# A change to a kernel

A Trainium2 kernel in Tile for eight cores. Each change is traced through the code before it is run; then its result is given, and at the end why.

## The inputs

From the reference program:

~~~python
kernel_name = 'mk_decoder_preln_d1_seqx_r8_2ab441'
~~~

The reference program's inputs, by name, type and shape, before any split over the cores:

~~~text
x: bfloat16 [4, 256, 128]
ctx_1024: bfloat16 [4, 256, 128]
L0_attn_W_qkv: bfloat16 [3072, 128]
L0_attn_b_qkv: bfloat16 [3072]
L0_attn_W_o: bfloat16 [128, 1024]
L0_attn_b_o: bfloat16 [128]
L0_xattn_Wq: bfloat16 [128, 128]
L0_xattn_bq: bfloat16 [128]
L0_xattn_Wk: bfloat16 [128, 128]
L0_xattn_bk: bfloat16 [128]
L0_xattn_Wv: bfloat16 [128, 128]
L0_xattn_bv: bfloat16 [128]
L0_xattn_Wo: bfloat16 [128, 128]
L0_xattn_bo: bfloat16 [128]
L0_ffn_Wr: bfloat16 [128, 8]
L0_ffn_br: bfloat16 [8]
L0_ffn_W1: bfloat16 [8, 128, 512]
L0_ffn_b1: bfloat16 [8, 512]
L0_ffn_W2: bfloat16 [8, 512, 128]
L0_ffn_b2: bfloat16 [8, 128]
~~~

## The kernel

This version passes the check below.

~~~python
import concourse.tile as tile, concourse.bass as bass
from concourse import mybir
from concourse.replica_groups import get_cc_xor_peer_info
BF = mybir.dt.bfloat16
F32 = mybir.dt.float32
A = mybir.ActivationFunctionType
AX = mybir.AxisListType
ALU = mybir.AluOpType
EPS_RMS = 1.1920929e-07
EPS_LN = 1e-05
ET = mybir.EngineType
I32 = mybir.dt.int32
DEN_LO, DEN_HI = 1.0e-25, 1.0e25
def input_shard_spec():
    return {
        "x": (("core_a", "core_b"), None, None),
        "ctx_1024": (("core_a", "core_b"), None, None),
        "L0_attn_W_qkv": ("hbm", None),
        "L0_attn_b_qkv": ("hbm",),
        "L0_attn_W_o": (None, "hbm"),
    }
def kernel(tc, ins, outs):
    nc = tc.nc
    out = outs[0]
    G = [list(range(8))]
    PE, DVE, ACT, POOL, SP = nc.tensor, nc.vector, nc.scalar, nc.gpsimd, nc.sync
    with tc.sbuf_pool(name="sb", bufs=1) as sb, tc.psum_pool(name="pp", bufs=7) as pp, tc.psum_pool(name="pw", bufs=1) as pw, \
            tc.manual_schedule(engines={ET.PE, ET.DVE, ET.Activation, ET.Pool, ET.SP}):
        def S(name, shape, dt=BF):
            return sb.tile(shape, dt, name=name)
        def bank():
            return pp.tile([128, 512], F32, name="bank")
        def bankb():
            return pp.tile([128, 1024], BF, name="bankb", tag="bank")
        def row(ap):
            return ap.rearrange("(o n) -> o n", o=1)
        def col(ap):
            return ap.rearrange("(p o) -> p o", o=1)
        xt = S("xt", [128, 2, 128])
        wqkv = S("wqkv", [128, 4, 3, 128])
        bq4 = S("bq4", [128, 128, 3])
        ctx = S("ctx", [128, 2, 128])
        wo = S("wo", [128, 4, 128])
        xw = {n: S("x" + n, [128, 128]) for n in ("Wk", "Wv", "Wq", "Wo")}
        xbc = {n: S("x" + n, [128, 1]) for n in ("bq", "bk", "bv")}
        xbo = S("xbo", [1, 128])
        xo = S("xo", [128, 128])
        bo = S("bo", [128, 128])
        wr = S("wr", [128, 8])
        br = S("br", [1, 8])
        b1c = S("b1c", [128, 128])
        b2 = S("b2", [8, 128])
        w1 = S("w1", [128, 8, 512])
        w2 = S("w2", [128, 8, 4, 128])
        zb = S("zb", [128, 512])
        DVE.memset(zb[:], 0.0)
        POOL.memset(bq4[:], 0.0)
        SP.dma_start(out=xt[:], in_=ins["x"][0].rearrange("(b p) d -> p b d", p=128))
        SP.dma_start(out=wqkv[:], in_=ins["L0_attn_W_qkv"].rearrange("(g p c) d -> p g c d", p=128, c=3))
        ACT.dma_start(out=bq4[0:4], in_=ins["L0_attn_b_qkv"].rearrange("(g p c) -> g p c", p=128, c=3))
        ACT.preload_act_table_set("natural_log_exp_and_others")
        ACT.dma_start(out=xbc["bk"][:], in_=col(ins["L0_xattn_bk"]))
        SP.dma_start(out=ctx[:], in_=ins["ctx_1024"][0].rearrange("(b p) d -> p b d", p=128))
        SP.dma_start(out=xw["Wk"][:], in_=ins["L0_xattn_Wk"][:, :])
        SP.dma_start(out=wo[:], in_=ins["L0_attn_W_o"].rearrange("o (g p) -> o g p", p=128))
        SP.dma_start(out=xw["Wv"][:], in_=ins["L0_xattn_Wv"][:, :])
        SP.dma_start(out=b1c[:, 0:32].rearrange("p (e c) -> p e c", c=4), in_=ins["L0_ffn_b1"].rearrange("e (p c) -> p e c", c=4))
        pid = SP.partition_id()
        SP.dma_start(out=xo[:], in_=ins["x"][0].rearrange("(p t) d -> p t d", t=2)[:, bass.ds(pid % 2, 1), :].rearrange("p t d -> p (t d)"))
        SP.dma_start(out=bo[:], in_=ins["L0_attn_b_o"][:].partition_broadcast(128))
        SP.dma_start(out=xbc["bv"][:], in_=col(ins["L0_xattn_bv"]))
        SP.dma_start(out=xbo[:], in_=row(ins["L0_xattn_bo"]))
        SP.dma_start(out=xw["Wo"][:], in_=ins["L0_xattn_Wo"][:, :])
        SP.dma_start(out=xw["Wq"][:], in_=ins["L0_xattn_Wq"][:, :])
        SP.dma_start(out=xbc["bq"][:], in_=col(ins["L0_xattn_bq"]))
        SP.dma_start(out=b2[:], in_=ins["L0_ffn_b2"][:, :])
        SP.dma_start(out=wr[:], in_=ins["L0_ffn_Wr"][:, :])
        SP.dma_start(out=br[:], in_=row(ins["L0_ffn_br"]))
        scratch = pw.tile([128, 512], F32, name="scratch")
        def warm(n, cols=512):
            for _ in range(n):
                PE.matmul(scratch[:, 0:cols], lhsT=zb[:, 0:128], rhs=zb[:, 0:cols], start=True, stop=True)
        mk0 = S("mk0", [128, 2, 256])
        DVE.memset(mk0[:], 0.0)
        epsr = S("epsr", [128, 2], F32)
        POOL.memset(epsr[:, 0:1], EPS_RMS * EPS_LN)
        POOL.memset(epsr[:, 1:2], EPS_LN)
        idf = S("idf", [128, 128], F32)
        POOL.memset(idf[:], 0.0)
        POOL.affine_select(out=idf[:], in_=idf[:], compare_op=ALU.not_equal, fill=1.0, base=0, pattern=[[-1, 128]], channel_multiplier=1)
        idb = S("idb", [128, 128])
        POOL.affine_select(out=mk0[:, :, 0:128], in_=mk0[:, :, 0:128], compare_op=ALU.is_ge, fill=-1.0e30, base=0, pattern=[[0, 2], [1, 128]], channel_multiplier=-1)
        onec = S("onec", [128, 1], F32)
        DVE.memset(onec[:], 1.0)
        ones = S("ones", [1, 128])
        DVE.memset(ones[:], 1.0)
        onesf = S("onesf", [1, 128], F32)
        DVE.memset(onesf[:], 1.0)
        V9 = S("V9", [128, 2, 16, 9])
        DVE.memset(V9[:, :, :, 8:9], 1.0)
        DVE.tensor_copy(idb[:], idf[:])
        pidv = DVE.partition_id()
        POOL.memset(b1c[:, 32:128], 0.0)
        hm = S("hm", [128, 16], F32)
        POOL.memset(hm[:], 1.0)
        POOL.affine_select(out=hm[:], in_=hm[:], compare_op=ALU.is_ge, fill=0.0, base=0, pattern=[[-8, 16]], channel_multiplier=1)
        POOL.affine_select(out=hm[:], in_=hm[:], compare_op=ALU.is_ge, fill=0.0, base=7, pattern=[[8, 16]], channel_multiplier=-1)
        hm4 = S("hm4", [128, 4], F32)
        bkf = S("bkf", [128, 1], F32)
        bqxf = S("bqxf", [128, 1], F32)
        POOL.tensor_copy(bkf[:], xbc["bk"][:])
        POOL.dma_start(out=w1[:], in_=ins["L0_ffn_W1"].rearrange("e d h -> d e h"))
        POOL.dma_start(out=w2[:], in_=ins["L0_ffn_W2"].rearrange("e (p c) d -> p e c d", c=4))
        xb = S("xb", [128, 128], F32)
        POOL.tensor_add(xb[:], xo[:], bo[:])
        def check_rows(d, name):
            n = d.shape[-1]
            c1 = S(name + "c", [128, n], F32)
            c2 = S(name + "d", [128, n], F32)
            cnt = S(name + "n", [128, 1], F32)
            DVE.tensor_scalar(c1[:], d, DEN_LO, None, op0=ALU.is_ge)
            DVE.scalar_tensor_tensor(c2[:], d, DEN_HI, c1[:], op0=ALU.is_le, op1=ALU.mult, accum_out=cnt[:])
            return cnt
        def check_sum(cnt):
            p = bank()
            PE.matmul(p[0:1, 0:1], lhsT=cnt[:], rhs=onec[:], start=True, stop=True)
            return p
        def check_flag(p, n, name):
            fl = S(name, [1, 1], I32)
            DVE.tensor_scalar(fl[:], p[0:1, 0:1], 128.0 * n - 0.5, None, op0=ALU.is_lt)
            return fl
        def load_flag(fl):
            return nc.values_load(fl[0:1, 0:1], engines=(ET.Pool, ET.Activation, ET.PE, ET.DVE), min_val=0, max_val=1,
                                  skip_runtime_bounds_check_because="the flag is the result of a comparison")
        def rstd(mv, name, rms):
            r = S(name, list(mv.shape[:-1]) + [1], F32)
            ACT.activation(r[:], mv[..., 1:2], A.Ln, bias=epsr[:, 0:1] if rms else epsr[:, 1:2], scale=(1.0 + EPS_RMS) if rms else 1.0)
            ACT.activation(r[:], r[:], A.Exp, scale=-0.5)
            return r
        warm(2)
        st = S("st", [128, 2, 6], F32)
        mv = S("mv", [128, 2, 2], F32)
        for b in range(2):
            DVE.bn_stats(st[:, b, :], xt[:, b, :])
        for b in range(2):
            DVE.bn_aggr(mv[:, b, :], st[:, b, :])
        rs = rstd(mv, "rs", True)
        nt = S("nt", [128, 2, 128])
        for b in range(2):
            DVE.tensor_scalar(nt[:, b, :], xt[:, b, :], mv[:, b, 0:1], rs[:, b, :], op0=ALU.subtract, op1=ALU.mult)
        UH = [(0, 2), (1, 3), (4, 6), (5, 7), (0, 2, 4, 6), (1, 3, 5, 7)]
        UN = [256, 256, 256, 256, 128, 128]
        St = [None] * 6
        def smask(u):
            St[u] = bank()
            rhs = mk0[:].rearrange("p a b -> p (a b)") if u < 4 else mk0[:, 0:1, 0:128].to_broadcast([128, 4, 128])
            PE.matmul(St[u][:], lhsT=idb[:], rhs=rhs, start=True, stop=False)
        WT = [S(f"WT{c}", [128, 4, 128]) for c in range(3)]
        def wtrans(c):
            p = bankb()
            for g in range(4):
                PE.transpose(p[:, g * 128 : (g + 1) * 128], wqkv[:, g, c, :], idb[:])
            return p
        def flat(t):
            return t[:].rearrange("p a b -> p (a b)")
        qkp = {}
        qkT = {(c, i): S(f"qkT{c}{i}", [128, 2, 256]) for c in range(2) for i in range(2)}
        def qkfill(c, i):
            qkp[c, i] = bank()
            PE.matmul(qkp[c, i][:], lhsT=bq4[:, :, c], rhs=idb[:, 2 * i : 2 * i + 2].unsqueeze(2).to_broadcast([128, 2, 256]), start=True, stop=False)
        def proj(c, i):
            for a in range(2):
                PE.matmul(qkp[c, i][:, a * 256 : (a + 1) * 256], lhsT=WT[c][:, 2 * i + a, :], rhs=nT[:], start=False, stop=(a == 1))
        def qkevac(eng, c, i, sl=slice(0, 256)):
            src = qkp[c, i][:].rearrange("p (a b) -> p a b", a=2)[:, :, sl]
            (ACT.copy if eng is ACT else DVE.tensor_copy)(qkT[c, i][:, :, sl], src)
        def smm(*us):
            for i in range(len(UH[us[0]])):
                for u in us:
                    h, n = UH[u][i], UN[u]
                    g, r = h // 2, slice(64 * (h % 2), 64 * (h % 2) + 64)
                    kb = 0 if u < 4 else 1
                    PE.matmul(St[u][:, i * n : (i + 1) * n], lhsT=qkT[1, g // 2][r, g % 2, kb * 128 : (kb + 1) * 128], rhs=qkT[0, g // 2][r, g % 2, kb * 128 : 256],
                              start=False, stop=(i == len(UH[u]) - 1))
        Eu = [S(f"E{u}", [128, len(UH[u]), UN[u]]) for u in range(6)]
        dens = S("dens", [128, 16], F32)
        UO = [0, 2, 4, 6, 8, 12]
        den = [dens[:, UO[u] : UO[u] + len(UH[u])] for u in range(6)]
        vs = [S(f"vs{u}", [128, len(UH[u]), 64]) for u in range(6)]
        def sexp(u, acc):
            n = UN[u]
            if acc:
                for i in range(len(UH[u])):
                    ACT.activation(Eu[u][:, i, :], St[u][:, i * n : (i + 1) * n], A.Exp, accum_out=dens[:, UO[u] + i : UO[u] + i + 1])
            else:
                ACT.activation(flat(Eu[u]), St[u][:], A.Exp)
        pv = [None, None]
        rec = S("rec", [128, 16], F32)
        def vrec(a, b):
            DVE.reciprocal(rec[:, a:b], dens[:, a:b])
        def vscale(u):
            n = len(UH[u])
            h0 = UH[u][0]
            src = pv[0 if u < 4 else 1][:].rearrange("p (h d) -> p h d", d=64)[:, h0 : h0 + 2 * n - 1 : 2, :]
            DVE.tensor_tensor(vs[u][:], src, rec[:, UO[u] : UO[u] + n].unsqueeze(2).to_broadcast([128, n, 64]), op=ALU.mult)
        smask(0)
        smask(1)
        warm(2)
        pw1 = wtrans(1)
        DVE.tensor_copy(flat(WT[1]), pw1[:, 0:512])
        pw0 = wtrans(0)
        ACT.copy(flat(WT[0]), pw0[:, 0:512])
        pT = bankb()
        for b in range(2):
            PE.transpose(pT[:, b * 128 : (b + 1) * 128], nt[:, b, :], idb[:])
        nT = S("nT", [128, 256])
        DVE.tensor_copy(nT[:], pT[:, 0:256])
        K0, K1 = slice(0, 128), slice(128, 256)
        qkfill(0, 0)
        qkfill(1, 0)
        proj(0, 0)
        proj(1, 0)
        qkevac(ACT, 0, 0)
        qkevac(DVE, 1, 0, K0)
        qkfill(0, 1)
        proj(0, 1)
        qkfill(1, 1)
        smm(0, 1)
        proj(1, 1)
        sexp(0, True)
        sexp(1, True)
        qkevac(DVE, 0, 1)
        qkevac(DVE, 1, 1, K0)
        pw2 = wtrans(2)
        smask(2)
        smask(3)
        DVE.tensor_copy(flat(WT[2]), pw2[:, 0:512])
        pc = bankb()
        for b in range(2):
            PE.transpose(pc[:, b * 128 : (b + 1) * 128], ctx[:, b, :], idb[:])
        cT = S("cT", [128, 256])
        DVE.tensor_copy(cT[:], pc[:, 0:256])
        qkevac(DVE, 1, 0, K1)
        qkevac(DVE, 1, 1, K1)
        DVE.reduce_sum(hm4[:], hm[:].rearrange("p (a j) -> p j a", j=4), axis=AX.X)
        def pvmm(kb):
            pv[kb] = bank()
            for g in range(4):
                PE.matmul(pv[kb][:, g * 128 : (g + 1) * 128], lhsT=idb[:, g : g + 1].to_broadcast([128, 128]), rhs=bq4[:, :, 2], start=(g == 0), stop=False)
            PE.matmul(pv[kb][:], lhsT=nT[:, kb * 128 : (kb + 1) * 128], rhs=flat(WT[2]), start=False, stop=True)
        smm(2, 3)
        sexp(2, True)
        sexp(3, True)
        pk = bank()
        PE.matmul(pk[:, 0:256], lhsT=xw["Wk"][:], rhs=cT[:], start=True, stop=True)
        kc = S("kc", [128, 256])
        pvmm(0)
        smask(4)
        smask(5)
        smm(4, 5)
        sexp(4, False)
        sexp(5, True)
        KX = S("KX", [128, 4, 256])
        def kx():
            for j in range(4):
                POOL.tensor_scalar(KX[:, j, :], kc[:], hm4[:, j : j + 1], None, op0=ALU.mult)
        vrec(0, 4)
        vscale(0)
        vscale(1)
        DVE.tensor_scalar(kc[:], pk[:, 0:256], bkf[:], None, op0=ALU.add)
        vrec(4, 8)
        vscale(2)
        vscale(3)
        kx()
        Wof = S("Wof", [128, 128], F32)
        wrf = S("wrf", [128, 8], F32)
        brf = S("brf", [1, 8], F32)
        b1f = S("b1f", [128, 32], F32)
        for d, t in ((b1f, b1c[:, 0:32]), (Wof, xw["Wo"][:]), (bqxf, xbc["bq"][:]), (wrf, wr[:]), (brf, br[:])):
            POOL.tensor_copy(d[:], t)
        pvmm(1)
        pwo = bankb()
        for g in range(4):
            PE.transpose(pwo[:, g * 128 : (g + 1) * 128], wo[:, g, :], idb[:])
        WoT = S("WoT", [128, 4, 128])
        ACT.copy(flat(WoT), pwo[:, 0:512])
        DVE.reduce_sum(dens[:, 8:12], Eu[4][:], axis=AX.X)
        vrec(8, 12)
        vscale(4)
        pz = [None] * 4
        def zfill(g):
            pz[g] = bank()
            PE.matmul(pz[g][:, 0:256], lhsT=zb[:, 0:128], rhs=zb[:, 0:256], start=True, stop=False)
        def zmm(h, kb):
            g = h // 2
            u = [i for i in range(6) if h in UH[i] and (i < 4) == (kb == 0)][0]
            i = UH[u].index(h)
            o = pz[g][64 * (h % 2) : 64 * (h % 2) + 64, 0:256]
            if kb == 0:
                PE.matmul(o, lhsT=vs[u][:, i, :], rhs=Eu[u][:, i, :], start=False, stop=False)
            else:
                PE.matmul(o[:, 128:256], lhsT=vs[u][:, i, :], rhs=Eu[u][:, i, :], start=False, stop=True)
        for g in range(4):
            zfill(g)
        for h in range(8):
            zmm(h, 0)
        for h in (0, 2, 4, 6):
            zmm(h, 1)
        warm(1)
        vrec(12, 16)
        vscale(5)
        for h in (1, 3, 5, 7):
            zmm(h, 1)
        cnt1 = check_rows(dens[:], "k1")
        pf1 = check_sum(cnt1)
        zT = [S(f"zT{g}", [128, 256]) for g in range(4)]
        part = S("part", [128, 2, 128], F32)
        def zevac():
            for g in range(4):
                (DVE.tensor_copy if g % 2 == 0 else ACT.copy)(zT[g][:], pz[g][:, 0:256])
        po = [None, None]
        def oproj():
            for qb in range(2):
                if po[qb] is None:
                    po[qb] = bank()
            for g in range(4):
                for qb in range(2):
                    PE.matmul(po[qb][:, 0:128], lhsT=zT[g][:, qb::2], rhs=WoT[:, g, :], start=(g == 0), stop=(g == 3))
        zevac()
        fl1 = check_flag(pf1, 16, "fl1")
        warm(1)
        oproj()
        rv1 = load_flag(fl1)
        with tc.If(rv1 > 0):
            nm1 = S("nm1", [128, 16], F32)
            for kb in range(2):
                pvmm(kb)
                for u in range(4) if kb == 0 else (4, 5):
                    n, k = UN[u], len(UH[u])
                    smask(u)
                    smm(u)
                    DVE.tensor_reduce(nm1[:, UO[u] : UO[u] + k], St[u][:].rearrange("p (h q) -> p h q", q=n), axis=AX.X, op=ALU.max, negate=True)
                    for i in range(k):
                        ACT.activation(Eu[u][:, i, :], St[u][:, i * n : (i + 1) * n], A.Exp, bias=nm1[:, UO[u] + i : UO[u] + i + 1], accum_out=dens[:, UO[u] + i : UO[u] + i + 1])
                    vrec(UO[u], UO[u] + k)
                    vscale(u)
            for g in range(4):
                zfill(g)
            for kb in range(2):
                for h in range(8):
                    zmm(h, kb)
            zevac()
            oproj()
        DVE.tensor_copy(part[:, 0, :], po[0][:, 0:128])
        ACT.copy(part[:, 1, :], po[1][:, 0:128])
        recv = S("recv", [128, 128], F32)
        with tc.collective(replica_groups=G, shared_outs=[recv[:]], sems=1, stream="pair") as cc:
            (sem,) = cc.sems
            for arm in tc.SwitchCoreId([ET.Pool], n=128):
                pi = get_cc_xor_peer_info(arm.logical, 1, node_id_4=arm.node_id_4)
                cc.remote_dma(recv[:], part[:, 1 - arm.logical % 2, :], remote_sem=sem, pid=pi.peer_pid, routing_id=pi.peer_routing_id, dma_engine_mask=pi.peer_dma_mask)
                cnt = bin(pi.peer_dma_mask).count("1")
            cc.wait_inc(sem, cnt, acquire=[recv[:]])
        pvv = bank()
        for b in range(2):
            PE.matmul(pvv[:, b * 128 : (b + 1) * 128], lhsT=cT[:, b * 128 : (b + 1) * 128], rhs=xw["Wv"][:], start=True, stop=True)
        pb1 = bankb()
        PE.transpose(pb1[:, 0:128], b1c[:], idb[:])
        b1T = S("b1T", [128, 128])
        ACT.copy(b1T[:], pb1[:, 0:128])
        ACT.copy(V9[:, :, :, 0:8], pvv[:, 0:256].rearrange("p (b h d) -> p b h d", b=2, d=8))
        pcv = bank()
        PE.matmul(pcv[:, 0:128], lhsT=xbc["bv"][:].to_broadcast([128, 128]), rhs=xw["Wo"][:], start=True, stop=False)
        PE.matmul(pcv[:, 0:128], lhsT=ones[:], rhs=xbo[:], start=False, stop=True)
        warm(6)
        x2a = S("x2a", [128, 128], F32)
        DVE.tensor_add(x2a[:], part[:, bass.ds(pidv % 2, 1), :].rearrange("p a b -> p (a b)"), xb[:])
        x2 = S("x2", [128, 128], F32)
        DVE.tensor_add(x2[:], x2a[:], recv[:])
        def layernorm(xin, name, dt, fill=None, y=None, mid=None):
            s6 = S(name + "s", [128, 6], F32)
            DVE.bn_stats(s6[:], xin[:])
            if mid:
                mid()
            m2 = S(name + "m", [128, 2], F32)
            DVE.bn_aggr(m2[:], s6[:])
            r = rstd(m2, name + "r", False)
            if fill:
                fill()
            y = y or S(name, [128, 128], dt)
            DVE.tensor_scalar(y[:], xin[:], m2[:, 0:1], r[:], op0=ALU.subtract, op1=ALU.mult)
            return y
        x2c = S("x2c", [128, 128], F32)
        n2 = layernorm(x2, "n2", BF, lambda: DVE.tensor_add(x2c[:], pcv[:, 0:128], x2[:]))
        pt2 = bankb()
        PE.transpose(pt2[:, 0:128], n2[:], idb[:])
        n2T = S("n2T", [128, 128])
        DVE.tensor_copy(n2T[:], pt2[:, 0:128])
        warm(1)
        pq2 = bank()
        PE.matmul(pq2[:, 0:128], lhsT=xw["Wq"][:], rhs=n2T[:], start=True, stop=True)
        QT = S("QT", [128, 128])
        DVE.tensor_scalar(QT[:], pq2[:, 0:128], bqxf[:], None, op0=ALU.add)
        warm(1)
        E2 = {(q, kb): S(f"E2_{q}{kb}", [128, 4, 128]) for q in range(4) for kb in range(2)}
        pO = [None, None]
        On = S("On", [128, 2, 64], F32)
        r16 = S("r16", [128, 2, 8, 1], F32)
        OT = [S(f"OT{i}", [128, 128], F32) for i in range(2)]
        def s2(hf, kb):
            ps = [bank(), bank()]
            for j in range(4):
                for qd in range(2):
                    quad = hf * 2 + qd
                    r = slice(32 * quad, 32 * quad + 32)
                    PE.matmul(ps[qd][:, j * 128 : (j + 1) * 128], lhsT=KX[r, j, kb * 128 : (kb + 1) * 128], rhs=QT[r, :], start=True, stop=True, tile_position=(32 * quad, 0))
            for qd in range(2):
                ACT.activation(flat(E2[hf * 2 + qd, kb]), ps[qd][:], A.Exp, scale=float(8.0**-0.5))
        def pv2(hf, t=None):
            pO[hf] = t or bank()
            for hh in range(8):
                for kb in range(2):
                    h = hf * 8 + hh
                    PE.matmul(pO[hf][:, hh * 9 : hh * 9 + 9], lhsT=E2[h // 4, kb][:, h % 4, :], rhs=V9[:, kb, h, :], start=(kb == 0), stop=(kb == 1))
            pOv = pO[hf][:, 0:72].rearrange("p (h d) -> p h d", d=9)
            DVE.reciprocal(r16[:, hf, :, :], pOv[:, :, 8:9])
            DVE.tensor_tensor(On[:, hf, :].rearrange("p (h d) -> p h d", d=8), pOv[:, :, 0:8], r16[:, hf, :, :].to_broadcast([128, 8, 8]), op=ALU.mult)
        def ot2(hf, t=None):
            pot = t or bank()
            r = slice(64 * hf, 64 * hf + 64)
            PE.transpose(pot[r, 0:128], On[:, hf, :], idf[:])
            DVE.tensor_copy(OT[hf][r, :], pot[r, 0:128])
        ph = [None] * 8
        def b1fill(e):
            ph[e] = bank()
            PE.matmul(ph[e][:], lhsT=b1T[:], rhs=idb[:, 4 * e : 4 * e + 4].unsqueeze(2).to_broadcast([128, 4, 128]), start=True, stop=False)
        s2(0, 0)
        s2(0, 1)
        warm(3)
        s2(1, 0)
        warm(3)
        pv2(0)
        s2(1, 1)
        warm(2)
        ot2(0)
        b1fill(0)
        pv2(1)
        px = [bank()]
        PE.matmul(px[0][:, 0:128], lhsT=OT[0][0:64, :], rhs=Wof[0:64, :], start=True, stop=False)
        cnt2 = check_rows(r16[:].rearrange("p a h o -> p (a h o)"), "k2")
        ot2(1)
        PE.matmul(px[0][:, 0:128], lhsT=OT[1][64:128, :], rhs=Wof[64:128, :], start=False, stop=True)
        pf2 = check_sum(cnt2)
        b1fill(1)
        b1fill(2)
        x3 = S("x3", [128, 128], F32)
        n3 = S("n3", [128, 128], F32)
        def ln3(k, fill=None, mid=None):
            DVE.tensor_add(x3[:], px[0][:, 0:128], x2c[:])
            layernorm(x3, "n3" + k, F32, fill, n3, mid)
        def xo2():
            b1fill(3)
            warm(3)
        rv2 = []
        fl2 = []
        ln3("a", lambda: rv2.append(load_flag(fl2[0])), lambda: fl2.append(check_flag(pf2, 16, "fl2")))
        xo2()
        with tc.If(rv2[0] > 0):
            scale = float(8.0**-0.5)
            nm2 = S("nm2", [128, 16], F32)
            Eq = S("Eq", [128, 256])
            ps, pe, px[0] = bank(), bankb(), bank()
            for h in range(16):
                r = slice(32 * (h // 4), 32 * (h // 4) + 32)
                PE.matmul(ps[:, 0:256], lhsT=QT[r, :], rhs=KX[r, h % 4, :], start=True, stop=True, tile_position=(32 * (h // 4), 0))
                DVE.tensor_reduce(nm2[:, h : h + 1], ps[:, 0:256], axis=AX.X, op=ALU.max, negate=True)
                DVE.tensor_scalar(nm2[:, h : h + 1], nm2[:, h : h + 1], scale, None, op0=ALU.mult)
                ACT.activation(Eq[:], ps[:, 0:256], A.Exp, bias=nm2[:, h : h + 1], scale=scale)
                for kb in range(2):
                    PE.transpose(pe[:, kb * 128 : (kb + 1) * 128], Eq[:, kb * 128 : (kb + 1) * 128], idb[:])
                for kb in range(2):
                    DVE.tensor_copy(E2[h // 4, kb][:, h % 4, :], pe[:, kb * 128 : (kb + 1) * 128])
            for hf in range(2):
                pv2(hf, ps)
                ot2(hf, ps)
                PE.matmul(px[0][:, 0:128], lhsT=OT[hf][64 * hf : 64 * hf + 64, :], rhs=Wof[64 * hf : 64 * hf + 64, :], start=(hf == 0), stop=(hf == 1))
            ln3("b")
        pt3 = bank()
        PE.transpose(pt3[:, 0:128], n3[:], idf[:])
        n3T = S("n3T", [128, 128])
        ACT.copy(n3T[:], pt3[:, 0:128])
        n3Tf = S("n3Tf", [128, 128], F32)
        DVE.tensor_copy(n3Tf[:], pt3[:, 0:128])
        H = [S(f"H{e}", [128, 512]) for e in range(8)]
        def up(e):
            fill = ph[e] is not None
            if not fill:
                ph[e] = bank()
            for c in range(4):
                PE.matmul(ph[e][:, c * 128 : (c + 1) * 128], lhsT=w1[:, e, c::4], rhs=n3T[:], start=not fill, stop=(not fill or c == 3))
        def relu_act(e):
            ACT.activation(H[e][:], ph[e][:], A.Relu)
        def relu_dve(e):
            DVE.tensor_scalar(H[e][:], ph[e][:], 0.0, None, op0=ALU.max)
        def relu_dve4(e):
            for c in range(4):
                DVE.tensor_scalar(H[e][:, c * 128 : (c + 1) * 128], ph[e][:, c * 128 : (c + 1) * 128], b1f[:, 4 * e + c : 4 * e + c + 1], 0.0, op0=ALU.add, op1=ALU.max)
        def relu_act4(e):
            for c in range(4):
                ACT.activation(H[e][:, c * 128 : (c + 1) * 128], ph[e][:, c * 128 : (c + 1) * 128], A.Relu, bias=b1f[:, 4 * e + c : 4 * e + c + 1])
        wn = S("wn", [128, 8], F32)
        fin = S("fin", [128, 128])
        yo = {}
        def down(e):
            yo[e] = bank()
            for c in range(4):
                PE.matmul(yo[e][:, 0:128], lhsT=H[e][:, c * 128 : (c + 1) * 128], rhs=w2[:, e, c, :], start=(c == 0), stop=(c == 3))
        def acc(e, prev, name):
            o = S(name, [128, 128], F32) if name else fin
            if prev is None:
                DVE.tensor_scalar(o[:], yo[e][:, 0:128], wn[:, e : e + 1], None, op0=ALU.mult)
            else:
                DVE.scalar_tensor_tensor(o[:], yo[e][:, 0:128], wn[:, e : e + 1], prev[:], op0=ALU.mult, op1=ALU.add)
            return o
        up(0)
        relu_act(0)
        psc = bank()
        PE.matmul(psc[:, 0:8], lhsT=onesf[:], rhs=brf[:], start=True, stop=False)
        PE.matmul(psc[:, 0:8], lhsT=n3Tf[:], rhs=wrf[:], start=False, stop=True)
        up(1)
        sc = S("sc", [128, 8], F32)
        DVE.tensor_copy(sc[:], psc[:, 0:8])
        top = S("top", [128, 8], F32)
        DVE.max(top[:], sc[:])
        ml = S("ml", [128, 1], F32)
        DVE.tensor_scalar(ml[:], top[:, 0:1], -1.0, None, op0=ALU.mult)
        relu_dve(1)
        ex = S("ex", [128, 8], F32)
        ACT.activation(ex[:], sc[:], A.Exp, bias=ml[:])
        up(2)
        relu_act(2)
        wgt = S("wgt", [128, 8], F32)
        ssm = S("ssm", [128, 1], F32)
        DVE.scalar_tensor_tensor(wgt[:], sc[:], top[:, 1:2], ex[:], op0=ALU.is_ge, op1=ALU.mult, accum_out=ssm[:])
        rsm = S("rsm", [128, 1], F32)
        DVE.reciprocal(rsm[:], ssm[:])
        DVE.tensor_scalar(wn[:], wgt[:], rsm[:], None, op0=ALU.mult)
        up(3)
        relu_act(3)
        up(4)
        down(0)
        a = acc(0, x3, "a0")
        relu_dve4(4)
        up(5)
        relu_act4(5)
        down(1)
        b = acc(1, None, "a1")
        pwt = bank()
        PE.transpose(pwt[0:8, 0:128], wn[:], idf[:])
        wnT = S("wnT", [8, 128])
        ACT.copy(wnT[:], pwt[0:8, 0:128])
        down(2)
        a = acc(2, a, "a2")
        b1fill(6)
        up(6)
        relu_act(6)
        down(3)
        b = acc(3, b, "a3")
        b1fill(7)
        up(7)
        relu_act(7)
        pb2 = bank()
        PE.matmul(pb2[:, 0:128], lhsT=wnT[:], rhs=b2[:], start=True, stop=True)
        down(4)
        a = acc(4, a, "a4")
        bb = S("ab", [128, 128], F32)
        DVE.tensor_add(bb[:], pb2[:, 0:128], b[:])
        down(5)
        a = acc(5, a, "a5")
        down(6)
        b = acc(6, bb, "a6")
        ab = S("abm", [128, 128], F32)
        DVE.tensor_add(ab[:], a[:], b[:])
        down(7)
        acc(7, ab, None)
        every = S("every", [128, 8, 128])
        with tc.collective(replica_groups=G, shared_outs=[every[:]], sems=1) as cc:
            (sem,) = cc.sems
            inc = cc.remote_dma_broadcast_einops(every[:], fin[:], remote_sem=sem, repeat="R p f -> S p R f")
            cc.wait_inc(sem, inc, acquire=[every[:]])
        SP.dma_start(out=out.rearrange("a (p t) d -> p a (t d)", t=2), in_=every[:].rearrange("p (a t) d -> p a (t d)", t=2))
~~~

## The check

Each version is built for the chip and then run in the instruction-level simulator with its race detector on. The run must end, and the outputs must be finite and agree with the reference within bounds. A version can fail by a data race, a semaphore race, a deadlock, NaN or inf, wrong values, a read of memory that it has not written, or a refusal by the build. The simulator fills memory that was never written with NaN and refuses most reads of bytes that still belong to an earlier tile. Tile gives a tile its slot at its first write; tiles of one tag take their slots in the order in which the code first writes them, while other ready work may be reordered; a deadlock over slots is found when the kernel is built.

## Change 1, to the kernel above

~~~diff
--- before.py
+++ after.py
@@ -113,12 +113,14 @@
         POOL.dma_start(out=w2[:], in_=ins["L0_ffn_W2"].rearrange("e (p c) d -> p e c d", c=4))
         xb = S("xb", [128, 128], F32)
         POOL.tensor_add(xb[:], xo[:], bo[:])
-        def check_rows(d, name):
+        def check_rows(d, name, mid=None):
             n = d.shape[-1]
             c1 = S(name + "c", [128, n], F32)
             c2 = S(name + "d", [128, n], F32)
             cnt = S(name + "n", [128, 1], F32)
             DVE.tensor_scalar(c1[:], d, DEN_LO, None, op0=ALU.is_ge)
+            if mid:
+                mid()
             DVE.scalar_tensor_tensor(c2[:], d, DEN_HI, c1[:], op0=ALU.is_le, op1=ALU.mult, accum_out=cnt[:])
             return cnt
         def check_sum(cnt):
@@ -153,6 +155,9 @@
         St = [None] * 6
         def smask(u):
             St[u] = bank()
+            if u in (2, 3):
+                PE.matmul(St[u][:].rearrange("p (a b) -> p a b", a=2)[:, :, 0:128], lhsT=idb[:], rhs=mk0[:, :, 0:128], start=True, stop=False)
+                return
             rhs = mk0[:].rearrange("p a b -> p (a b)") if u < 4 else mk0[:, 0:1, 0:128].to_broadcast([128, 4, 128])
             PE.matmul(St[u][:], lhsT=idb[:], rhs=rhs, start=True, stop=False)
         WT = [S(f"WT{c}", [128, 4, 128]) for c in range(3)]
@@ -180,8 +185,10 @@
                     h, n = UH[u][i], UN[u]
                     g, r = h // 2, slice(64 * (h % 2), 64 * (h % 2) + 64)
                     kb = 0 if u < 4 else 1
-                    PE.matmul(St[u][:, i * n : (i + 1) * n], lhsT=qkT[1, g // 2][r, g % 2, kb * 128 : (kb + 1) * 128], rhs=qkT[0, g // 2][r, g % 2, kb * 128 : 256],
-                              start=False, stop=(i == len(UH[u]) - 1))
+                    lhsT = qkT[1, g // 2][r, g % 2, kb * 128 : (kb + 1) * 128]
+                    for a, b in ((0, 128), (128, 256)) if u in (2, 3) else ((0, n),):
+                        PE.matmul(St[u][:, i * n + a : i * n + b], lhsT=lhsT, rhs=qkT[0, g // 2][r, g % 2, kb * 128 + a : kb * 128 + b],
+                                  start=False, stop=(b == n and i == len(UH[u]) - 1))
         Eu = [S(f"E{u}", [128, len(UH[u]), UN[u]]) for u in range(6)]
         dens = S("dens", [128, 16], F32)
         UO = [0, 2, 4, 6, 8, 12]
@@ -276,8 +283,6 @@
         wrf = S("wrf", [128, 8], F32)
         brf = S("brf", [1, 8], F32)
         b1f = S("b1f", [128, 32], F32)
-        for d, t in ((b1f, b1c[:, 0:32]), (Wof, xw["Wo"][:]), (bqxf, xbc["bq"][:]), (wrf, wr[:]), (brf, br[:])):
-            POOL.tensor_copy(d[:], t)
         pvmm(1)
         pwo = bankb()
         for g in range(4):
@@ -306,13 +311,13 @@
             zmm(h, 0)
         for h in (0, 2, 4, 6):
             zmm(h, 1)
-        warm(1)
         vrec(12, 16)
-        vscale(5)
-        for h in (1, 3, 5, 7):
+        cnt1 = check_rows(dens[:], "k1", lambda: vscale(5))
+        for h in (1, 3):
             zmm(h, 1)
-        cnt1 = check_rows(dens[:], "k1")
         pf1 = check_sum(cnt1)
+        for h in (5, 7):
+            zmm(h, 1)
         zT = [S(f"zT{g}", [128, 256]) for g in range(4)]
         part = S("part", [128, 2, 128], F32)
         def zevac():
@@ -326,11 +331,10 @@
             for g in range(4):
                 for qb in range(2):
                     PE.matmul(po[qb][:, 0:128], lhsT=zT[g][:, qb::2], rhs=WoT[:, g, :], start=(g == 0), stop=(g == 3))
+        fl1 = check_flag(pf1, 16, "fl1")
         zevac()
-        fl1 = check_flag(pf1, 16, "fl1")
-        warm(1)
+        rv1 = load_flag(fl1)
         oproj()
-        rv1 = load_flag(fl1)
         with tc.If(rv1 > 0):
             nm1 = S("nm1", [128, 16], F32)
             for kb in range(2):
@@ -369,6 +373,8 @@
         b1T = S("b1T", [128, 128])
         ACT.copy(b1T[:], pb1[:, 0:128])
         ACT.copy(V9[:, :, :, 0:8], pvv[:, 0:256].rearrange("p (b h d) -> p b h d", b=2, d=8))
+        for d, t in ((bqxf, xbc["bq"][:]), (Wof, xw["Wo"][:]), (wrf, wr[:]), (brf, br[:]), (b1f, b1c[:, 0:32])):
+            ACT.copy(d[:], t)
         pcv = bank()
         PE.matmul(pcv[:, 0:128], lhsT=xbc["bv"][:].to_broadcast([128, 128]), rhs=xw["Wo"][:], start=True, stop=False)
         PE.matmul(pcv[:, 0:128], lhsT=ones[:], rhs=xbo[:], start=False, stop=True)
@@ -406,7 +412,7 @@
         pO = [None, None]
         On = S("On", [128, 2, 64], F32)
         r16 = S("r16", [128, 2, 8, 1], F32)
-        OT = [S(f"OT{i}", [128, 128], F32) for i in range(2)]
+        OT = S("OT", [128, 128], F32)
         def s2(hf, kb):
             ps = [bank(), bank()]
             for j in range(4):
@@ -425,11 +431,11 @@
             pOv = pO[hf][:, 0:72].rearrange("p (h d) -> p h d", d=9)
             DVE.reciprocal(r16[:, hf, :, :], pOv[:, :, 8:9])
             DVE.tensor_tensor(On[:, hf, :].rearrange("p (h d) -> p h d", d=8), pOv[:, :, 0:8], r16[:, hf, :, :].to_broadcast([128, 8, 8]), op=ALU.mult)
-        def ot2(hf, t=None):
+        def wo2(p, t=None):
             pot = t or bank()
-            r = slice(64 * hf, 64 * hf + 64)
-            PE.transpose(pot[r, 0:128], On[:, hf, :], idf[:])
-            DVE.tensor_copy(OT[hf][r, :], pot[r, 0:128])
+            PE.transpose(pot[:, 0:128], On[:].rearrange("p a b -> p (a b)"), idf[:])
+            DVE.tensor_copy(OT[:], pot[:, 0:128])
+            PE.matmul(p[:, 0:128], lhsT=OT[:], rhs=Wof[:], start=True, stop=True)
         ph = [None] * 8
         def b1fill(e):
             ph[e] = bank()
@@ -442,25 +448,22 @@
         pv2(0)
         s2(1, 1)
         warm(2)
-        ot2(0)
         b1fill(0)
         pv2(1)
         px = [bank()]
-        PE.matmul(px[0][:, 0:128], lhsT=OT[0][0:64, :], rhs=Wof[0:64, :], start=True, stop=False)
         cnt2 = check_rows(r16[:].rearrange("p a h o -> p (a h o)"), "k2")
-        ot2(1)
-        PE.matmul(px[0][:, 0:128], lhsT=OT[1][64:128, :], rhs=Wof[64:128, :], start=False, stop=True)
+        wo2(px[0])
         pf2 = check_sum(cnt2)
-        b1fill(1)
-        b1fill(2)
+        for e in range(1, 4):
+            b1fill(e)
         x3 = S("x3", [128, 128], F32)
         n3 = S("n3", [128, 128], F32)
         def ln3(k, fill=None, mid=None):
             DVE.tensor_add(x3[:], px[0][:, 0:128], x2c[:])
             layernorm(x3, "n3" + k, F32, fill, n3, mid)
         def xo2():
-            b1fill(3)
-            warm(3)
+            b1fill(4)
+            warm(2)
         rv2 = []
         fl2 = []
         ln3("a", lambda: rv2.append(load_flag(fl2[0])), lambda: fl2.append(check_flag(pf2, 16, "fl2")))
@@ -469,7 +472,7 @@
             scale = float(8.0**-0.5)
             nm2 = S("nm2", [128, 16], F32)
             Eq = S("Eq", [128, 256])
-            ps, pe, px[0] = bank(), bankb(), bank()
+            ps, pe, px[0] = scratch, bankb(), bank()
             for h in range(16):
                 r = slice(32 * (h // 4), 32 * (h // 4) + 32)
                 PE.matmul(ps[:, 0:256], lhsT=QT[r, :], rhs=KX[r, h % 4, :], start=True, stop=True, tile_position=(32 * (h // 4), 0))
@@ -482,8 +485,7 @@
                     DVE.tensor_copy(E2[h // 4, kb][:, h % 4, :], pe[:, kb * 128 : (kb + 1) * 128])
             for hf in range(2):
                 pv2(hf, ps)
-                ot2(hf, ps)
-                PE.matmul(px[0][:, 0:128], lhsT=OT[hf][64 * hf : 64 * hf + 64, :], rhs=Wof[64 * hf : 64 * hf + 64, :], start=(hf == 0), stop=(hf == 1))
+            wo2(px[0], ps)
             ln3("b")
         pt3 = bank()
         PE.transpose(pt3[:, 0:128], n3[:], idf[:])
@@ -524,65 +526,63 @@
             return o
         up(0)
         relu_act(0)
-        psc = bank()
-        PE.matmul(psc[:, 0:8], lhsT=onesf[:], rhs=brf[:], start=True, stop=False)
-        PE.matmul(psc[:, 0:8], lhsT=n3Tf[:], rhs=wrf[:], start=False, stop=True)
+        psc, pwt, pb2 = scratch[:, 0:8], scratch[0:8, 128:256], scratch[:, 256:384]
+        PE.matmul(psc, lhsT=onesf[:], rhs=brf[:], start=True, stop=False)
+        PE.matmul(psc, lhsT=n3Tf[:], rhs=wrf[:], start=False, stop=True)
+        sc = S("sc", [128, 8], F32)
+        DVE.tensor_copy(sc[:], psc)
         up(1)
-        sc = S("sc", [128, 8], F32)
-        DVE.tensor_copy(sc[:], psc[:, 0:8])
+        relu_act(1)
+        up(2)
         top = S("top", [128, 8], F32)
         DVE.max(top[:], sc[:])
         ml = S("ml", [128, 1], F32)
         DVE.tensor_scalar(ml[:], top[:, 0:1], -1.0, None, op0=ALU.mult)
-        relu_dve(1)
         ex = S("ex", [128, 8], F32)
         ACT.activation(ex[:], sc[:], A.Exp, bias=ml[:])
-        up(2)
         relu_act(2)
+        up(3)
+        relu_act(3)
+        up(4)
         wgt = S("wgt", [128, 8], F32)
         ssm = S("ssm", [128, 1], F32)
         DVE.scalar_tensor_tensor(wgt[:], sc[:], top[:, 1:2], ex[:], op0=ALU.is_ge, op1=ALU.mult, accum_out=ssm[:])
+        relu_dve(4)
         rsm = S("rsm", [128, 1], F32)
         DVE.reciprocal(rsm[:], ssm[:])
         DVE.tensor_scalar(wn[:], wgt[:], rsm[:], None, op0=ALU.mult)
-        up(3)
-        relu_act(3)
-        up(4)
         down(0)
         a = acc(0, x3, "a0")
-        relu_dve4(4)
         up(5)
         relu_act4(5)
         down(1)
         b = acc(1, None, "a1")
-        pwt = bank()
-        PE.transpose(pwt[0:8, 0:128], wn[:], idf[:])
-        wnT = S("wnT", [8, 128])
-        ACT.copy(wnT[:], pwt[0:8, 0:128])
-        down(2)
-        a = acc(2, a, "a2")
         b1fill(6)
         up(6)
         relu_act(6)
-        down(3)
-        b = acc(3, b, "a3")
+        down(2)
+        a = acc(2, a, "a2")
         b1fill(7)
         up(7)
         relu_act(7)
-        pb2 = bank()
-        PE.matmul(pb2[:, 0:128], lhsT=wnT[:], rhs=b2[:], start=True, stop=True)
+        wnT = S("wnT", [8, 128])
+        PE.transpose(pwt, wn[:], idf[:])
+        DVE.tensor_copy(wnT[:], pwt)
+        down(3)
+        b = acc(3, b, "a3")
         down(4)
+        PE.matmul(pb2, lhsT=wnT[:], rhs=b2[:], start=True, stop=True)
         a = acc(4, a, "a4")
         bb = S("ab", [128, 128], F32)
-        DVE.tensor_add(bb[:], pb2[:, 0:128], b[:])
+        DVE.tensor_add(bb[:], pb2, b[:])
+        ab = S("abm", [128, 128], F32)
+        DVE.tensor_add(ab[:], a[:], bb[:])
         down(5)
-        a = acc(5, a, "a5")
+        a = acc(5, ab, "a5")
         down(6)
-        b = acc(6, bb, "a6")
-        ab = S("abm", [128, 128], F32)
-        DVE.tensor_add(ab[:], a[:], b[:])
+        a = acc(6, a, "a6")
         down(7)
-        acc(7, ab, None)
+        acc(7, a, None)
         every = S("every", [128, 8, 128])
         with tc.collective(replica_groups=G, shared_outs=[every[:]], sems=1) as cc:
             (sem,) = cc.sems
~~~

### Trace

1. The hunks in order.
 - `check_rows` gains `mid`, called between its two DVE instructions.
 - `smask` for u in (2, 3) masks columns 0:128 of each 256-column half of a `bank`.
 - `smm` splits units 2 and 3 into two 128-column matmuls.
 - Five POOL casts (`b1f`, `Wof`, `bqxf`, `wrf`, `brf`) leave the attention phase.
 - `warm(1)` goes, `vscale(5)` runs inside `check_rows`, and `check_sum` moves between `zmm` of heads 3 and 5.
 - `check_flag` precedes `zevac`, and `load_flag` precedes `oproj`.
 - The casts return as `ACT.copy` after `V9`.
 - `OT` becomes one [128,128] tile; `ot2` becomes `wo2`.
 - `b1fill` covers 1..3 early and 4 in `xo2`.
 - The second `If` uses `scratch` as `ps`.
 - `psc`, `pwt`, `pb2` become slices of `scratch`, and the expert tail is reordered.

2. Mask matmul. The output view is `[:, :, 0:128]` of [128,2,256], and the rhs `mk0[:, :, 0:128]` has shape [128,2,128]. Both hold 256 elements per partition. Are columns 128:256 and 384:512 left with wrong contents? The first matmul has `start=True`, which by the Trainium skill's PSUM page clears the bits of the whole 2 KiB bank. A matmul without it overwrites where the bit is clear.

3. `smm(2, 3)` by hand, u=2, h=4, i=0, n=256, kb=0. Trip (0,128) adds q·k to columns 0:128 over the mask. Trip (128,256) writes columns 128:256, bits clear, with rhs `qkT[..., 128:256]`. For i=1 the columns are 256:384 (add) and 384:512 (overwrite). The dropped mask columns were `mk0[:, :, 128:256]`, left at 0.0 by the DVE memset, so the sum is unchanged. `sexp` reads 0:512, all written. `stop` is true only at b=256, i=1.

4. Other units take `((0, n),)`. For u=4, kb=1 the rhs is 128:256 and the output 128 wide; for u=0 it is 0:256. Both equal the old operands. The recomputation in the first `If` calls the same pair, mask first, on fresh banks.

5. `check_rows(dens[:], "k1", lambda: vscale(5))`. `dens[:, 12:16]` comes from `sexp(5, True)`, columns 8:12 from `reduce_sum`. `vrec(12, 16)` precedes `vscale(5)`. `c1` and `cnt` are untouched by `vscale`, and the accumulator belongs to the later instruction. DVE does not wait on a later PE instruction here: `vscale(5)` needs only `pv[1]`, filled earlier.

6. PE order is now zmm(1), zmm(3), the `pf1` matmul, zmm(5), zmm(7). Can `pf1` get a slot among seven? Live are `pz` 0..3 and perhaps `pv[1]`, `St[5]` and `pwo`. Their readers `vscale(5)`, `sexp(5)` and `ACT.copy(WoT)` are all issued without needing `pf1` or heads 5 and 7. A slot comes free, and `pz[2]` and `pz[3]` lie in other banks, so `start=True` on `pf1` does not clear their bits.

7. Flag movement. DVE writes `fl1` from `pf1`, then evacuates `pz[0]` and `pz[2]`. PE loads the flag and then runs `oproj`, which needs `zT`. The chain PE(pf1) → DVE(fl1) → PE(load) has no return edge. ACT's `zT1`, `zT3` copies precede its own load. `po` is allocated before the `If`, rewritten inside with `start=(g == 0)`, and read after it. No cycle.

8. Moved casts. First reads: `bqxf` in `QT`, `Wof` in `wo2`, `wrf`/`brf` in the router, `b1f` in `relu_act4(5)`. All come after the `ACT.copy` loop. Sources are DMA tiles, plus `b1c[:, 0:32]`, whose DMA is separate from the POOL memset of 32:128. Shapes match, e.g. `brf` [1,8] from `br` [1,8]. Is a bf16 to fp32 SBUF copy legal on ACT? ScalarE reads and writes SBUF, and the copy function needs no special table. Does any earlier reader remain? `kx()` and `kc` use `hm4` and `bkf`, still made before.

9. `wo2`. `On` viewed as [128,128] has column 64*hf + 8*hh + d, which is head hf*8+hh. Transposed, row 64*hf+8*hh+d meets the same row of `Wof`. The sum over K=128 equals the two former K=64 sums. Both halves of `On` are written by `pv2(0)` and `pv2(1)` first. Output is fp32, 128 columns, one bank.

10. Slots around it. First writes run `ph0`, `pO[1]`, `pot`, `px`, `pf2`, `ph1`, `ph2`, `ph3`, `ph4`. `ph3` needs a seventh slot at most: live are `ph0`, `px`, `pf2`, `ph1`, `ph2`, with `pO[1]` and `pot` freed by DVE instructions already issued. `ph4` finds `ph0..3`, `px`, `pf2`: six held, one free. No deadlock.

11. Second `If`. Held: `ph0..ph4`, five. `pe` and the new `px[0]` make seven; old `px` and `pf2` were last read by `ln3("a")`'s add and `check_flag`. A third `bank()` would have made eight, but `ps` is `scratch`. `pv2(hf, ps)` and `wo2(px[0], ps)` call no `bank()`. Exactly seven fits.

12. Does `scratch` in that role clash? Per head, PE writes 0:256, DVE and ACT read; all accesses name one tile, so its dependencies and bank tracking order them. `pv2(1, ps)` overwrites 0:72 after DVE has read head half 0. Each nine-column group is closed (kb=0, kb=1) before the next start, so cleared bits drop no sum. `wo2` then transposes into 0:128 after `On` is complete, as `On` is its operand.

13. Shared bank in the tail. `psc` is columns 0:8, `pwt` rows 0:8 of 128:256, `pb2` 256:384. Is a collision or cleared group possible? `psc`'s two matmuls are adjacent; `sc` reads them; `wn` descends from `sc`; the `pwt` transpose reads `wn`; `wnT` reads `pwt`; the `pb2` matmul reads `wnT`; `bb` reads `pb2`. Every PE write follows the previous DVE read by data. No `warm` occurs after `xo2`. The start flag clears bits, not data.

14. Expert fills. `ph[1..4]` come from `b1fill` and `up` keeps `start=False`, so `relu_act(1)`, `relu_act(2)`, `relu_act(3)` and `relu_dve(4)` have the bias. Expert 5 has no fill and uses `relu_act4` with `b1f`. `b1fill(6)` and `b1fill(7)` precede their `up`. Columns for e=4 are 16:20, within the 32 valid rows of `b1T`.

15. Tail banks and cycles. After `pt3`, five `ph` and `pt3` are held: six. `down(0)` takes one more. `up(5)` can wait for `ph0..ph3`, freed by ACT relus that need `ex` ← `ml` ← `sc` ← `psc`, all earlier on PE. `relu_dve(4)` needs `up(4)`, also earlier. No return edge.

16. The sum: a = x3+0+2+4, b = 1+3, `bb` = b + b2 term, `ab` = a + `bb`, then 5, 6, 7 into `fin`. Each expert appears once. Names `a5`, `a6`, `abm` are single.

17. No fault was found. The riskiest new access is the accumulation into unmasked columns of `St[2]` and `St[3]`, closed by `start=True` in the mask matmul clearing the bank. Next is the seven-bank count in the second `If`, closed by `ps, pe, px[0] = scratch, bankb(), bank()`. The version is expected to pass.

Verdict before the run: it passes the check (chance of passing: 90 in 100).

### Result

The version passed the check.

## Why change 1 passed

A near version deadlocked:

~~~text
concourse.bass_interp.DeadlockException: Deadlock detected!
Tile bank_874 (needed by I-871, BassTileConditionalBlock from kernel.py::471) is waiting for a slot of tag 'bank' (without tag= or offset=, a tile's tag is its name) of pool 'pp' (bufs=7); only 5 of that tag's slots are held (by bank_809, bank_842, bank_844, bank_846, bank_867), but this control-flow block can't start until as many are free as its body uses.
If the tiles on a line above must be live at the same time, raise bufs= for their tag or give some of them another tag.
[cut]
~~~

From that version to this one:

~~~diff
--- before.py
+++ after.py
@@ -189,5 +189,5 @@
                     for a, b in ((0, 128), (128, 256)) if u in (2, 3) else ((0, n),):
                         PE.matmul(St[u][:, i * n + a : i * n + b], lhsT=lhsT, rhs=qkT[0, g // 2][r, g % 2, kb * 128 + a : kb * 128 + b],
-                                  start=(a > 0), stop=(a > 0 or i == len(UH[u]) - 1))
+                                  start=False, stop=(b == n and i == len(UH[u]) - 1))
         Eu = [S(f"E{u}", [128, len(UH[u]), UN[u]]) for u in range(6)]
         dens = S("dens", [128, 16], F32)
@@ -473,5 +473,5 @@
             nm2 = S("nm2", [128, 16], F32)
             Eq = S("Eq", [128, 256])
-            ps, pe, px[0] = bank(), bankb(), bank()
+            ps, pe, px[0] = scratch, bankb(), bank()
             for h in range(16):
                 r = slice(32 * (h // 4), 32 * (h // 4) + 32)
~~~

The tightest place is the second `If`. The change puts one more bias fill ahead of it: `for e in range(1, 4)` plus `b1fill(4)` in `xo2`, with `ph[0]` already filled. That keeps five `bank` tiles alive until the expert relus, which come after the block.

The near version opened the block with `ps, pe, px[0] = bank(), bankb(), bank()`. That is three slots, and only 7 − 5 = 2 were free. The message says so: "only 5 of that tag's slots are held", and the block "can't start until as many are free as its body uses". The five named tiles are likely `ph[0]` to `ph[4]`. With `ps = scratch`, from pool `pw`, the body needs two and fits. The rule comes from the message. Before the change, four fills plus three tiles also made seven.

The other differing line, `start=(a > 0)`, is a separate fault that the deadlock kept from running. At i=0 the second piece would clear the whole bank's bits (PSUM page). On a chip the i=1 piece at columns 256:384 would then overwrite its mask instead of adding to it, giving wrong scores in units 2 and 3 (not run). `start=False` leaves the mask matmul as the only clear.

On a chip. No chip run of this version is shown, and a pass in the simulator leaves that open.

The trace in hindsight. The forecast was right. Step 11 decided it: five held plus `pe` and `px[0]` is seven, and a third `bank()` makes eight, as the near run showed. Steps 2 and 3 closed the accumulation risk with the right bank-wide rule.

Step 15 is false in "`ph0..ph3`, freed by ACT relus that need `ex`": `relu_act(0)` and `relu_act(1)` are issued before `ex`, and only `relu_act(2)` and `relu_act(3)` follow it on the ACT queue. Its conclusion stands, since `ex` depends only on earlier PE work.

The result settles the slot doubts of steps 6, 10, 11 and 15 for the build, and the shared `scratch` of step 13 for the simulator. It does not show that the recomputation body of the second `If` was executed.

To carry over. When a change keeps one more tile alive across a conditional block whose body uses none of the tiles held at its entry, as at the second `If` here, add the slots held at its entry to all the slots of that tag its body uses, and compare with `bufs`. When a masked PSUM accumulation is split into pieces, check that no later piece sets `start` while mask columns in that bank are still to be added to.
